# A change to a kernel

A Trainium2 kernel in raw Bass. Each change is traced through the code before it is run; then its result is given, and at the end why.

## The inputs

The reference program's inputs, by name, type and shape:

~~~text
x: float32 [16, 512, 256]
ctx_512: float32 [16, 1601, 128]
g_xattn: float32 [1]
g_ffn: float32 [1]
L0_xattn_Wk: float32 [256, 256]
L0_xattn_bk: float32 [256]
L0_xattn_Wq: float32 [256, 256]
L0_xattn_bq: float32 [256]
L0_xattn_Wv: float32 [256, 256]
L0_xattn_bv: float32 [256]
L0_xattn_Wck: float32 [128, 256]
L0_xattn_bck: float32 [256]
L0_xattn_Wcq: float32 [256, 256]
L0_xattn_bcq: float32 [256]
L0_xattn_Wcv: float32 [128, 256]
L0_xattn_bcv: float32 [256]
L0_xattn_Wp: float32 [256, 256]
L0_xattn_bp: float32 [256]
L0_ffn_Wg: float32 [256, 32]
L0_ffn_W1: float32 [32, 256, 128]
L0_ffn_W2: float32 [32, 128, 256]
L0_ffn_W3: float32 [32, 256, 128]
L0_ffn_Ws1: float32 [256, 256]
L0_ffn_Ws2: float32 [256, 256]
L0_ffn_Ws3: float32 [256, 256]
~~~

## The kernel

This version passes the check below. Parts that the changes do not touch are left out, as marked.

~~~python
from contextlib import ExitStack
import numpy as np
import concourse.bass as bass
from concourse import mybir
F32 = mybir.dt.float32
BF16 = mybir.dt.bfloat16
I32 = mybir.dt.int32
U32 = mybir.dt.uint32
ALU = mybir.AluOpType
ACT = mybir.ActivationFunctionType
AX = mybir.AxisListType
PARTS = "PFMLX"
class Event:
    def __init__(self, sem, by=1, **events):
        self.sem, self.by = sem, by
# ... lines 16 to 42 left out
    def wait_ge(self, ev, part, i, alone=False):
        key = (ev, part)
        if self.seen.get(key, -(10**9)) >= i:
            return
        self.seen[key] = i
        value = part.start(ev) + i * ev.by
        if isinstance(value, int) and value <= 0:
            return
        assert isinstance(value, int) or (ev.n["P"] + ev.n["F"] + i) > 0
        self.e.wait_ge(ev.sem, value)
        if (self.alone or alone) and not isinstance(value, int):
            self.e.sem_inc(self.spare, 1)
def limits(B):
    tokens = 512 * B
    pairs, E, GR = 4 * tokens, 32, 256
    cap = 4 * pairs // E
    stride = cap + GR
    groups = -(-((pairs + E * (GR - 1)) // GR) // 4) * 4
    dump = E * stride
    return tokens, cap, stride, groups, dump
ROW = 256 + 1 + 32
T, C, TC, CC, H, D = 512, 256, 1601, 128, 16, 16
NQ, KC = T // 128, C // 128
NCT = (TC + 127) // 128
REST = TC - 128 * (NCT - 1)
VE = D + 1
VW = 8 * VE
E, K = 32, 4
# ... lines 71 to 77 stand in the diff
    ch, r = divmod(n, SLOTS // 2)
    v, r = divmod(r, NCT + NQ)
    return (ch, v, "cross", r) if r < NCT else (ch, v, "self", r - NCT)
def shape_of(kind, kt):
    if kind == "cross":
        return (128 if kt < NCT - 1 else REST), 0, kt, T + 128 * kt
# ... lines 84 to 99 left out
ROUTE = ([("fetch",), ("soft_a",), ("soft_b",)] + [(f, k) for k in range(K) for f in ("choose_a", "choose_b")]
         + [("rank",), ("pick",), ("rows_a",), ("rows_b",)])
SCATTER = [("scatter", q, k) for q in range(NQ) for k in range(K)]
DEFERRED = ("split", "value", "shift", "outproj", "hidden", "shared")
def plan(kind):
    if kind == "P":
        return [[x] for x in [("trans", "ln1", kc) for kc in range(KC)] + split_items(0) + stack_items(0) + stack_items(1) + value_items(0)
# ... lines 107 to 114 stand in the diff
            out[at + n].append(it)
            load[at + n] += cost
    def fill(lo, hi, items, costs):
        level = (sum(costs) + sum(load[lo:hi])) / (hi - lo)
        i, due = 0, 0.0
        for n in range(lo, hi):
            due += level - load[n]
            while i < len(items) and (due >= costs[i] / 2 or n == hi - 1):
                out[n].append(items[i])
                due -= costs[i]
                i += 1
    fin, more = kind in "ML", kind in "FM"
    quad, early = HALF // 2, 6
    deal(0, (2, 3, 5, 7, 9), value_items(1), 1.35)
    deal(0, (12, 16, 20), stack_items(2), 0.0)
    deal(0, (50, 54, 58), stack_items(3), 0.0)
    if fin:
        deal(0, (8, 24, 28, 29, 30, 31, 37, 39, 40, 41), FINISH[:10], 0.9)
        deal(0, (43, 46), FINISH[10:12], 2.9)
        deal(0, (49, 50, 51, 52), FINISH[12:], 0.8)
    if more:
        deal(0, (42, 54, 47, 53, 55, 56), [("load_x",), ("load_ctx",), ("stats1",), ("norm1",)]
             + [("trans", "ln1", kc) for kc in range(KC)], 0.5)
        deal(0, (57, 60, 63, 66, 69, 72, 75), split_items(0), 1.8)
        deal(HALF, range(24, 41, 4), value_items(0), 1.35)
        deal(HALF, range(47, 66, 3), split_items(1), 1.8)
    if fin:
        deal(HALF, (9, 10, 11, 12, 13, 14, 15, 16, 17, 18, 19, 22, 23, 24, 25), ROUTE, 1.0)
        deal(HALF, range(28, 28 + len(SCATTER)), SCATTER, 0.0)
# ... lines 144 to 149 stand in the diff
    for q in range(1, 5 if more else 4):
        fill(at, quad * q - early, *max_items(q % 4))
        at = quad * q - early
        deal(at, (0, 1), [("whole", q % 4), ("shift", q % 4)], 0.3)
    return [sorted(here, key=lambda it: it[0] in DEFERRED) for here in out]
BANKS = {"trans": 1, "split": 1, "value": 1, "own": 1, "cross": 1, "rest": 1, "shift": 1, "outproj": 1, "router": 1,
         "hidden": 2, "shared": 1, "rank": 1, "spread": 2, "table": 1}
PLACES = (((0, 2), (11, 16)), ((2, 5), (16, 21)), ((5, 8), (21, 27)), ((8, 11), (27, 32)))
class Plan:
    def __init__(self, kind):
# ... lines 160 to 162 left out
        for here in self.items:
            for it in here:
                for i in range(BANKS.get(it[0], 0)):
                    self.bank[it, i], self.turn[it, i], self.number[it, i] = n % RB, self.uses[n % RB] + 1, n + 1
                    self.uses[n % RB] += 1
# ... lines 168 to 174 stand in the diff
    SCALE = 1.0 / float(np.sqrt(D))
    EPS = 1e-5
    with ExitStack() as ctx:
        def sb(name, shape, dt=F32):
            return ctx.enter_context(nc.sbuf_tensor(name, shape, dt))
# ... lines 180 to 186 left out
        wg = sb("wg", [128, KC, E])
# ... lines 188 to 198 left out
        QW, KW = 4 * 2 * T, 4 * (T + TC + 1)
        cut = lambda at, n: stacks[:, at:at + n].rearrange("p (h c) -> p h c", h=4)
# ... lines 201 to 203 left out
        SW = T + TC - 2 * 512 + 1
# ... lines 205 to 208 left out
        xt = sb("xt", [128, KC, T])
        ct = sb("ct", [128, TC])
        yg = sb("yg", [128, 2, T])
        oc = sb("oc", [128, 2, T])
        num = sb("num", [128, 2, T])
        den = sb("den", [128, 2, T])
# ... lines 215 to 220 left out
        lgt = sb("lgt", [128, NQ, E])
# ... lines 222 to 224 left out
        ps = ctx.enter_context(nc.psum_tensor("scores", [128, SB, 512], F32))
        pm = ctx.enter_context(nc.psum_tensor("ring", [128, RB, 512], F32))
        po = ctx.enter_context(nc.psum_tensor("outs", [128, 512], F32))
        xr = ct[:, 0:NQ * C].rearrange("p (q c) -> p q c", c=C)
        cnt = sb("cnt", [128, E])
        down = sb("down", [128, E])
# ... lines 231 to 237 stand in the diff
        xs = split[0][:, 0:2 * NQ * ROW].bitcast(F32)
        xs3 = xs.rearrange("p (q c) -> p q c", c=ROW)
        room = split[1][:, :].bitcast(F32)
        cuts = np.cumsum([0, K * NQ * E, K * NQ * E] + 3 * [NQ * E] + 4 * [K * NQ] + [3 * NQ, NQ * E // 2]).tolist()
        hot, pick, sm, eq, place, best, wt, rowf, ok, tot = (room[:, a:b] for a, b in zip(cuts[:10], cuts[1:11]))
        mem = room[:, cuts[10]:cuts[11]].bitcast(BF16)
# ... lines 244 to 256 stand in the diff
        spare_rows = dump + T * K
        v3 = lambda a: a.rearrange("p (q e) -> p q e", e=E)
        v4 = lambda a: a.rearrange("p (k f) -> p k f", k=K)
        by_q = lambda a: a.unsqueeze(2).broadcast_to([128, NQ, E])
        by_e = lambda a: a.unsqueeze(1).broadcast_to([128, NQ, E])
        def event(name, by=1, **n):
            return Event(ctx.enter_context(nc.semaphore(f"s_{name}")), by, **n)
# ... lines 264 to 267 left out
        ring = event("ring", **{k: p.entries for k, p in PLANS.items()})
# ... lines 269 to 279 left out
        guess = event("guess", P=1, F=1, M=2, L=1, X=1)
        ln1 = event("ln1", P=4, F=4, M=4)
        xn2 = event("xn2", M=4, L=4, X=4)
# ... lines 283 to 294 stand in the diff
        mixed = event("mixed", **each(4))
        narrow = event("narrow", 16, **each(4))
        inv_out = event("inv_out", 16, **each(4))
        spread = event("spread", 16, **each(4))
        packed = event("packed", 4 * 16, **each(4))
        scattered = event("scattered", 16, M=16, L=16, X=16)
        loaded = event("loaded", 16, P=LOADS)
# ... lines 302 to 310 left out
        xn_out = event("xn_out", 16, M=1, L=1, X=1)
        x1_out = event("x1_out", 16, M=1, L=1, X=1)
# ... lines 313 to 319 stand in the diff
            ev.n["P"] = 1
        spare = {e: ctx.enter_context(nc.semaphore(f"spare_{e}")) for e in ("pe", "act", "dve", "pool", "sp")}
        def full(eng, part, it, i=0):
            eng.wait_ge(ring, part, PLANS[part.kind].number[it, i])
        def read(eng, part, it, i=0, **how):
            p = PLANS[part.kind]
            eng.wait_ge(freed[p.bank[it, i]], part, p.turn[it, i], **how)
        def bank_of(part, it, i=0):
            return PLANS[part.kind].bank[it, i]
        def free_of(part, it, i=0):
            return freed[bank_of(part, it, i)].sem
        def split_of(ch, kind):
            i, wt_, n0, n, at = {
                "cq": (2, wcq, 0, T, 0), "q": (0, wq, 0, T, T),
                "k": (1, wk, 0, T, 0), "ck0": (3, wck, 0, 512, T),
# ... lines 335 to 340 stand in the diff
        next_of = lambda part: 0 if part.kind == "P" else part.b + 1
        shift_no = lambda part, g: 1 if part.kind == "P" else g or 4
# ... lines 343 to 345 left out
        def pe_program(eng):
# ... lines 347 to 351 left out
            def scores(part, n, pair):
                ch, v, kind, kt = slot_of(n)
                m, q0, _, k0 = shape_of(kind, kt)
                qc = 0 if kind == "cross" else T
                g = 2 * ch + v
                for p in range(2):
# ... lines 358 to 362 left out
                    eng.matmul(ps[0:m, k, q0:T], kst[g][0:KR + 2, j, k0:k0 + m],
                               qst[g][0:KR + 2, j, qc + q0:qc + T], start=True, stop=True).then_inc(scored.sem, 1)
            def weighted(part, n):
                ch, v, kind, kt = slot_of(n % SLOTS)
                m, q0, vi, _ = shape_of(kind, kt)
# ... lines 368 to 380 left out
                for j in range(4):
                    hl = 4 * v + j
                    mm = eng.matmul(po[32 * j:32 * j + 32, q0:T], vt[ch][0:m, VW * vi + VE * hl:VW * vi + VE * hl + 32],
                                    prob[0:m, n % 2, j, q0:T], start=kt == 0, stop=last)
                    if j == 3:
                        mm.then_inc(summed.sem, 1)
            def item(part, it):
# ... lines 388 to 433 left out
                elif what == "cross":
# ... lines 435 to 437 left out
                    eng.matmul(dst, qst[g][0:KR, j, 128 * qt:128 * qt + 128],
                               kst[g][0:KR, j, T + 512 * of:T + 512 * of + 512], start=True, stop=True).then_inc(ring.sem, 1)
                elif what == "rest":
# ... lines 441 to 443 left out
                    for qt in range(NQ):
                        mm = eng.matmul(dst[:, 66 * qt:66 * qt + 66], qst[g][0:KR, j, 128 * qt:128 * qt + 128],
                                        kst[g][0:KR, j, T + TC - 66:T + TC], start=True, stop=True)
                        if qt == NQ - 1:
                            mm.then_inc(ring.sem, 1)
                elif what == "own":
# ... lines 450 to 453 left out
                    eng.matmul(dst[:, 0:n], qst[g][0:KR, j, T + 128 * qt:T + n], kst[g][0:KR, j, 0:n], start=True, stop=False)
# ... lines 455 to 468 left out
                elif what == "router":
# ... lines 470 to 472 left out
                    for q in range(NQ):
                        for kc in range(KC):
                            mm = eng.matmul(dst[:, E * q:E * q + E], xt[:, kc, 128 * q:128 * q + 128], wg[:, kc, :],
# ... lines 476 to 495 left out
                elif what == "spread":
                    for i in range(2):
                        dst = take(part, it, i)
                        pe.wait_ge(copied, part, 0)
                        eng.matmul(dst[64:128, :], sel[:, :], oc[:, i, :], start=True, stop=True).then_inc(ring.sem, 1)
                elif what == "table":
                    dst = take(part, it)
                    pe.wait_ge(tabled, part, 29)
                    eng.transpose(dst[0:2 * NC2, 0:128], tab.rearrange("p k c -> p (k c)"), ident[:, :]).then_inc(ring.sem, 1)
                elif what == "rank":
                    dst = take(part, it)
                    pe.wait_ge(routed, part, 30)
                    for q in range(NQ + 1):
                        for p in range(min(q, NQ - 1) + 1):
                            mm = eng.matmul(dst[:, E * q:E * q + E], (tri if p == q else ones)[:, :], mem[:, E * p:E * p + E],
# ... lines 511 to 525 left out
                    if n or not part.first:
                        weighted(part, n - 1)
# ... lines 528 to 534 stand in the diff
            for b in range(1, B - 1):
                run(Part("M", b, B - 2))
            run(Part("L", B - 1, B - 2))
            left = Part("X", B - 1, B - 2)
            weighted(left, -1)
# ... lines 540 to 545 stand in the diff
                for p in range(2):
                    i, j = 4 * n + 2 * pair + p, 2 * pair + p
                    act.wait_ge(scored, part, i + 1)
                    act.wait_ge(summed, part, n - 1)
                    eng.activation(prob[0:m, n % 2, j, q0:T], ps[0:m, i % SB, q0:T], ACT.Exp, scale=SCALE).then_inc(exped.sem, 1)
# ... lines 551 to 617 left out
            act.wait_ge(consts, start, CONSTS)
            for g in range(4):
                flat = kst[g][KR:KR + 2, :, :].rearrange("p h c -> p (h c)")
                n = KW // 128 * 128
                eng.dma_start(flat[:, 0:n].rearrange("p (a c) -> p a c", c=128),
                              ones[0:2, :].unsqueeze(1).broadcast_to([2, n // 128, 128])).then_inc(oned.sem, 16)
                eng.dma_start(flat[:, n:KW], ones[0:2, 0:KW - n]).then_inc(oned.sem, 16)
# ... lines 625 to 631 stand in the diff
                run(Part("M", b, B - 2))
            run(Part("L", B - 1, B - 2))
            left = Part("X", B - 1, B - 2)
            outs(left, -1)
            run(left)
        def dve_program(eng):
            dve = Engine(eng, spare["dve"])
            def row_stats(part, src, which):
# ... lines 640 to 646 left out
                eng.tensor_scalar(var[:, :], mv[:, :, 1], EPS, None, ALU.add).then_inc(ln.sem, 1)
                dve.wait_ge(ln, part, at + 9)
                dve.wait_ge(newton, part, 16 * (stats_no(part, which) - 1))
                eng.tensor_scalar(rstd[:, :].bitcast(I32), var[:, :].bitcast(I32), -0.5, float(0x5F3759DF), ALU.mult, ALU.add
# ... lines 651 to 662 left out
            def tables(part):
                done = [0]
                def then(op):
                    op.then_inc(tabled.sem, 1)
                    done[0] += 1
# ... lines 668 to 677 stand in the diff
                a, o, n = gend, gtmp, 1
                while n < E:
                    then(eng.tensor_tensor(o[:, n:E], a[:, n:E], a[:, 0:E - n], ALU.add))
                    then(eng.tensor_copy(o[:, 0:n], a[:, 0:n]))
                    a, o, n = o, a, 2 * n
                last = a[:, E - 1:E]
                then(eng.tensor_scalar(gcl, gid, 1.0, last, ALU.add, ALU.min))
                then(eng.tensor_scalar(gcl, gcl, -1.0, None, ALU.add))
                then(eng.tensor_tensor(le, per(a), bc(gcl), ALU.is_le))
                then(eng.tensor_tensor(les, le, per(a), ALU.mult))
                then(eng.tensor_reduce(tab[:, 0, :], le, AX.X, ALU.add))
                then(eng.tensor_reduce(tmp[:, 0, :], les, AX.X, ALU.max))
                then(eng.tensor_tensor(tmp[:, 0, :], gcl, tmp[:, 0, :], ALU.subtract))
                then(eng.tensor_scalar(tmp[:, 0, :], tmp[:, 0, :], 256.0, None, ALU.mult))
                then(eng.tensor_scalar(tmp[:, 1, :], tab[:, 0, :], float(stride), None, ALU.mult))
                then(eng.tensor_tensor(tab[:, 1, :], tmp[:, 0, :], tmp[:, 1, :], ALU.add))
                then(eng.tensor_scalar(tmp[:, 0, :], gid, last, None, ALU.is_ge))
                then(eng.tensor_scalar(tmp[:, 1, :], tab[:, 1, :], -1.0, float(spare_rows), ALU.mult, ALU.add))
                then(eng.tensor_tensor(tmp[:, 1, :], tmp[:, 1, :], tmp[:, 0, :], ALU.mult))
                then(eng.tensor_tensor(tab[:, 1, :], tab[:, 1, :], tmp[:, 1, :], ALU.add))
            def item(part, it):
# ... lines 699 to 724 left out
                elif what == "router":
                    full(dve, part, it)
                    eng.tensor_copy(lgt[:, :, :], pm[:, bank_of(part, it), 0:E * NQ].rearrange("p (q e) -> p q e", e=E)
# ... lines 728 to 736 left out
                elif what == "soft_b":
                    dve.wait_ge(soft, part, 1)
                    step(part, 3, lambda: eng.tensor_reduce(tot[:, NQ:2 * NQ], v3(sm), AX.X, ALU.add))
# ... lines 740 to 743 left out
                    eng.tensor_scalar(xs3[:, :, C:C + 1], token[:, :].unsqueeze(2), float(T * fin_of(part)), None, ALU.add
# ... lines 745 to 763 left out
                elif what == "spread":
# ... lines 765 to 770 left out
                    dve.wait_ge(spread, part, -1)
                    eng.tensor_tensor(num[:, :, :], num[:, :, :], den[:, :, :], ALU.mult).then_inc(mixed.sem, 1)
                    dve.wait_ge(mixed, part, -1)
                    eng.tensor_tensor(yg[:, 1, :], num[:, 0, :], num[:, 1, :], ALU.add).then_inc(mixed.sem, 1)
                elif what == "table":
                    tables(part)
                    full(dve, part, it)
                    eng.tensor_copy(tabt[0:2 * NC2, :], pm[0:2 * NC2, bank_of(part, it), 0:128]).then_inc(free_of(part, it), 1)
                elif what == "rank":
# ... lines 780 to 783 left out
                    eng.tensor_tensor(cnt[:, :], cnt[:, :], src[:, E * NQ:E * NQ + E], ALU.add).then_inc(free_of(part, it), 1)
# ... lines 785 to 798 left out
            def second(part, it):
                what = it[0]
                if what == "split":
# ... lines 802 to 806 left out
                    eng.scalar_tensor_tensor(out=rest[:, no % 2, 0:n], in0=pm[:, bank_of(part, it), 0:n], scalar=bcol[:, i, ch:ch + 1],
                                             in1=first, op0=ALU.add, op1=ALU.subtract).then_inc(free_of(part, it), 1)
# ... lines 809 to 814 left out
                elif what == "value":
# ... lines 816 to 821 left out
                    for i in range(nk):
                        op = eng.tensor_tensor(
                            vt[ch][0:n, VW * (k0 + i):VW * (k0 + i + 1)].rearrange("p (h e) -> p h e", e=VE)[:, :, 0:D],
                            src[:, 128 * i:128 * i + 128].rearrange("p (h d) -> p h d", d=D),
                            (bvb if k0 >= NCT else bcvb)[0:n, cs].rearrange("p (h d) -> p h d", d=D), ALU.add)
                        if i == nk - 1:
                            op.then_inc(free_of(part, it), 1)
                elif what == "outproj":
# ... lines 830 to 832 left out
                    eng.scalar_tensor_tensor(out=xr[:, q, :], in0=pm[:, bank_of(part, it), 0:C], scalar=gates[:, 0:1], in1=xr[:, q, :],
                                             op0=ALU.mult, op1=ALU.add).then_inc(free_of(part, it), 1)
# ... lines 835 to 838 left out
                elif what == "hidden":
# ... lines 840 to 842 left out
                    eng.scalar_tensor_tensor(out=sig_g[:, 1, :], in0=sig_g[:, 0, :], scalar=1.0, in1=pm[:, bank_of(part, it), :],
                                             op0=ALU.add, op1=ALU.mult).then_inc(free_of(part, it), 1)
# ... lines 845 to 848 left out
                elif what == "shared":
# ... lines 850 to 853 left out
                    eng.scalar_tensor_tensor(out=xr[:, q, :], in0=pm[:, bank_of(part, it), 0:C], scalar=gates[:, 1:2], in1=xr[:, q, :],
                                             op0=ALU.mult, op1=ALU.add).then_inc(free_of(part, it), 1)
# ... lines 856 to 874 left out
            start = Part("P", 0, B - 2)
            item(start, ("stats1",))
# ... lines 877 to 887 stand in the diff
            for b in range(1, B - 1):
                run(Part("M", b, B - 2))
            run(Part("L", B - 1, B - 2))
            run(Part("X", B - 1, B - 2))
        def pool_program(eng):
            pool = Engine(eng, spare["pool"], alone=True)
            def inverse_root(part, which):
                at = 16 * (stats_no(part, which) - 1)
                pool.wait_ge(guess, part, stats_no(part, which))
                for i in range(4):
# ... lines 898 to 902 left out
                    eng.tensor_scalar(newt[:, :], newt[:, :], -0.5, 1.5, ALU.mult, ALU.add).then_inc(newton.sem, 1)
                    pool.wait_ge(newton, part, at + 4 * i + 3)
                    eng.tensor_tensor(rstd[:, :], rstd[:, :], newt[:, :], ALU.mult).then_inc(newton.sem, 1)
            def mask(part, n):
                ch, v, kind, kt = slot_of(n)
                if kind == "self":
                    q0 = 128 * kt
                    pool.wait_ge(exped, part, 4 * n + 4)
                    eng.affine_select(out=prob[:, n % 2, :, q0:q0 + 128], in_=prob[:, n % 2, :, q0:q0 + 128],
                                      compare_op=ALU.is_ge, fill=0.0, base=0, pattern=[[0, 4], [1, 128]],
                                      channel_multiplier=-1).then_inc(masked.sem, 1)
            def sums(part, n):
# ... lines 915 to 919 left out
                if part.kind != "X":
                    pool.wait_ge(inv_out, part, g)
                    eng.dma_start(dsum[:, :], bass.AP(oc[:, :, :].tensor, D * 2 * T, [[32 * 2 * T, 4], [32, 32], [1, 32]])
# ... lines 923 to 926 left out
            def inverses_out(part, g):
                pool.wait_ge(inverse, part, g + 1)
                pool.wait_ge(spread, part, g)
                eng.dma_start(scr["inverses"].rearrange("j (r c) -> (j r) c", c=32), dsum[:, :]).then_inc(inv_out.sem, 16)
            def inverses_in(part, g):
# ... lines 932 to 934 left out
                eng.dma_start(den[64 * v:64 * v + 64, :, :].rearrange("p a n -> p (a n)"),
                              scr["inverses"].unsqueeze(1).broadcast_to([4, D, 2 * T])).then_inc(spread.sem, 16)
            def divide(part, g):
                pool.wait_ge(packed, part, g + 1)
                pool.wait_ge(spread, part, g + 1)
# ... lines 940 to 943 left out
                eng.tensor_tensor(yg[:, g % 4 // 2, :], num[:, 0, :], num[:, 1, :], ALU.add).then_inc(mixed.sem, 1)
# ... lines 945 to 947 left out
            def item(part, it):
# ... lines 949 to 951 left out
                elif what == "bias":
                    pool.wait_ge(xr_in, part, 1)
                    for q in range(NQ):
                        eng.tensor_tensor(xr[:, q, :], xr[:, q, :], bpt[:, :], ALU.add).then_inc(biased.sem, 1)
                elif what == "scatter":
                    q, k = it[1:]
# ... lines 958 to 963 stand in the diff
            def second(part, it):
                what = it[0]
# ... lines 966 to 1004 left out
            eng.memset(ident[:, :], 0.0).then_inc(consts.sem, 1)
            eng.memset(maskb[:, :], 0.0).then_inc(consts.sem, 1)
            pool.wait_ge(consts, start, 2)
            eng.affine_select(out=ident[:, :], in_=ident[:, :], compare_op=ALU.not_equal, fill=1.0, base=0,
                              pattern=[[-1, 128]], channel_multiplier=1).then_inc(consts.sem, 1)
            eng.affine_select(out=maskb[:, :], in_=maskb[:, :], compare_op=ALU.is_ge, fill=-1e30, base=0,
                              pattern=[[-1, 128]], channel_multiplier=1).then_inc(consts.sem, 1)
            pool.wait_ge(consts, start, 3)
            eng.tensor_copy(identb[:, :], ident[:, :]).then_inc(consts.sem, 1)
            eng.memset(tri[:, :], 1.0).then_inc(consts.sem, 1)
            pool.wait_ge(consts, start, 6)
            eng.affine_select(out=tri[:, :], in_=tri[:, :], compare_op=ALU.is_gt, fill=0.0, base=0,
                              pattern=[[1, 128]], channel_multiplier=-1).then_inc(consts.sem, 1)
            eng.memset(ones[:, :], 1.0).then_inc(consts.sem, 1)
            eng.memset(cnt[:, :], 0.0).then_inc(consts.sem, 1)
            eng.iota(down[:, :], pattern=[[-1, E]], base=E, channel_multiplier=0,
                     allow_small_or_imprecise_dtypes=True).then_inc(consts.sem, 1)
            eng.iota(over[:, :], pattern=[[128, K * NQ]], base=dump, channel_multiplier=1,
# ... lines 1023 to 1035 stand in the diff
                run(Part("M", b, B - 2))
            run(Part("L", B - 1, B - 2))
            left = Part("X", B - 1, B - 2)
# ... lines 1039 to 1050 stand in the diff
            def item(part, it):
                what = it[0]
                if what == "load_x":
                    if part.fin:
                        full(sp, part, ("trans", "xn2", KC - 1))
                        sp.wait_ge(xn_out, part, 1)
                    else:
                        sp.wait_ge(ring, part, 0)
                    eng.dma_start(xa[:, :, :], x[next_of(part)].rearrange("(q p) c -> p q c", p=128)).then_inc(x_in.sem, 16)
                elif what == "load_ctx":
                    if part.kind != "P":
                        full(sp, part, value_items(1)[3])
                    if part.fin:
                        sp.wait_ge(x1_out, part, 1)
                    eng.dma_start(ct[:, :], ctx_t[next_of(part)][:, 0:TC]).then_inc(ctx_in.sem, 16)
                elif what == "stack":
                    g, kind = it[1:]
                    ch, v = divmod(g, 2)
                    dst, parts, done, c0 = {"q": (qst, QP, stacked, 0), "ck0": (kst, KP, stacked, 0),
                                            "ck3": (kst, KP, stacked_rest, 2 * T)}[kind]
                    cn = cut_cols[kind]
                    if part.kind != "P":
                        sp.wait_ge(scored, part, 4 * (NCT + NQ) * (g + 1) if ch == 0 else 0)
                    i = 1 if kind == "ck0" else 0
                    sp.wait_ge(wrote[i], part, 0 if ch else 2 if kind == "ck3" else 1)
                    for r, src in enumerate(parts):
                        eng.dma_start(dst[g][D * r:D * r + D, :, c0:c0 + cn],
                                      scr["parts"][ch, PIECES.index(kind), src][64 * v:64 * v + 64, 0:cn].rearrange(
                                          "(h d) c -> d h c", d=D)).then_inc(done[g].sem, 16)
                elif what == "xr":
                    if part.kind == "X":
                        sp.wait_ge(ring, part, 0)
                    else:
                        full(sp, part, value_items(1)[3])
                    sp.wait_ge(x1_out, part, 0)
                    eng.dma_start(xr[:, :, :], x[fin_of(part)].rearrange("(q p) c -> p q c", p=128)).then_inc(xr_in.sem, 16)
                elif what == "norm2":
                    sp.wait_ge(xn2, part, 4)
                    eng.dma_start(tiles(scr["xn"], fin_of(part)), xa[:, :, :]).then_inc(xn_out.sem, 16)
                elif what == "fetch":
                    sp.wait_ge(xn_out, part, 1)
                    for i in range(2):
                        sp.wait_ge(wrote[i], part, (2 - i) if part.more else 0)
                    if part.kind == "X":
                        sp.wait_ge(scattered, part, 0)
                    else:
                        full(sp, part, ("shared", NQ - 1))
                    eng.dma_start(xs3[:, :, 0:C], tiles(scr["xn"], fin_of(part))).then_inc(xs_in.sem, 16)
                elif what == "experts":
                    i = it[1]
                    sp.wait_ge(scored, part, 4 * (NCT + NQ) * (i + 1) if part.kind == "L" else 0)
                    for lo, hi in PLACES[i]:
                        at = 0
                        for name in ("W1", "W3"):
                            for kc in range(KC):
                                n = w[name].shape[2]
                                eng.dma_start(wall[:, lo:hi, at:at + n], w[name][lo:hi, 128 * kc:128 * kc + 128, :].rearrange(
                                    "e p c -> p e c")).then_inc(walled.sem, 16)
                                at += n
                        eng.dma_start(wall[:, lo:hi, at:at + C], w["W2"][lo:hi].rearrange("e p c -> p e c")).then_inc(walled.sem, 16)
                elif what == "table":
                    read(sp, part, it)
                    for k in range(2):
# ... lines 1114 to 1135 stand in the diff
                    ch, kind = it[1], it[2]
                    i, wt_, n0, n, at, piece, no = split_of(ch, kind)
                    cn = cut_cols[kind]
                    sp.wait_ge(low, part, no + 1)
                    if part.kind != "P":
                        for g in range(2 * ch, 2 * ch + 2):
                            sp.wait_ge((stacked_rest if kind == "ck3" else stacked)[g], part, ch)
                    eng.dma_start(scr["parts"][ch, PIECES.index(kind)][:, :, 0:cn].rearrange("k p c -> p k c"),
                                  split[piece % 2][:, :].rearrange("p (k c) -> p k c", k=3)[:, :, 0:cn]
                                  ).then_inc(wrote[piece % 2].sem, 16)
                elif what == "shift":
                    g = it[1]
                    read(sp, part, it)
                    if part.kind != "P":
                        sp.wait_ge(scored, part, 4 * (NCT + NQ) if g == 0 else 0)
# ... lines 1151 to 1153 left out
                elif what == "shared" and it[1] == NQ - 1:
                    for q in range(NQ):
                        read(sp, part, ("shared", q))
                    eng.dma_start(tiles(scr["sums0"], fin_of(part)), xr[:, :, :]).then_inc(x1_out.sem, 16)
# ... lines 1158 to 1189 left out
            sp.wait_ge(loaded, start, LOADS)
            sp.wait_ge(consts, start, CONSTS)
            run(start)
            run(Part("F", 0, B - 2))
            for b in range(1, B - 1):
                run(Part("M", b, B - 2))
            run(Part("L", B - 1, B - 2))
# ... lines 1197 to 1203 stand in the diff
        block.scalar(act_program)
        block.vector(dve_program)
        block.gpsimd(pool_program)
        block.sync(sp_program)
def build_experts(nc, B, scr, wall, table):
    E, C, H, KC, GR = 32, 256, 128, 2, 256
    tokens, cap, stride, groups, dump = limits(B)
    spare_rows = dump + T * K
    U, UW, UO = 8, 4, 4
    turns = groups // U
    with ExitStack() as ctx:
        def sb(name, shape, dt=F32):
            return ctx.enter_context(nc.sbuf_tensor(name, shape, dt))
        we = [sb(f"e_we{i}", [128, 2 * KC * H + C]) for i in range(UW)]
        ident = sb("e_ident", [128, 128])
        xin = [sb(f"e_xin{i}", [128, 2, ROW]) for i in range(U)]
        tok = [sb(f"e_tok{i}", [128, 2], I32) for i in range(U)]
# ... lines 1221 to 1226 left out
        NT = -(-groups // 128) * 128 + 4
        pt = [ctx.enter_context(nc.psum_tensor(f"e_pt{i}", [128, KC, GR], F32)) for i in range(2)]
        phd = [ctx.enter_context(nc.psum_tensor(f"e_ph{i}", [128, 2, GR], F32)) for i in range(2)]
        py = [ctx.enter_context(nc.psum_tensor(f"e_py{i}", [128, 2, C], F32)) for i in range(2)]
        def event(name, by=1, **n):
            return Event(ctx.enter_context(nc.semaphore(f"e_{name}")), by, **n)
        four = dict(F=U, M=U, X=U)
        consts = event("consts", F=2)
# ... lines 1235 to 1247 left out
        spare = {e: ctx.enter_context(nc.semaphore(f"e_spare_{e}")) for e in ("pe", "act", "dve", "pool", "sp")}
# ... lines 1249 to 1253 left out
        def pe_program(eng):
# ... lines 1255 to 1283 left out
            def run(part):
                if part.first:
                    pe.wait_ge(consts, part, 2)
# ... lines 1287 to 1296 left out
        def act_program(eng):
            act_ = Engine(eng, spare["act"])
            held = {}
# ... lines 1300 to 1304 left out
            def weights(part, g):
# ... lines 1306 to 1311 left out
                eng.copy(we[g % UW][:, :], wall[:, bass.ds(e, 1), :].rearrange("p o c -> p (o c)")).then_inc(we_done.sem, 1)
                act_.wait_ge(xin_in[g % U], part, g // U + 1)
                act_.wait_ge(evicted, part, g - (U - 1))
                eng.copy(wcol[g % U][:, :].unsqueeze(2), xin[g % U][:, :, bass.ds(e + (C + 1), 1)]).then_inc(weighed.sem, 1)
# ... lines 1316 to 1332 left out
        def dve_program(eng):
            dve = Engine(eng, spare["dve"])
            def silu(part, g):
# ... lines 1336 to 1338 left out
                eng.scalar_tensor_tensor(out=sl[i][:, :], in0=th[i][:, :], scalar=1.0, in1=phd[i][:, 0, :],
                                         op0=ALU.add, op1=ALU.mult).then_inc(silued.sem, 1)
# ... lines 1341 to 1344 left out
            def name(part, g):
# ... lines 1346 to 1348 left out
                eng.tensor_copy(tok[u][:, :].unsqueeze(2), xin[u][:, :, C:C + 1]).then_inc(named.sem, 1)
# ... lines 1350 to 1367 left out
        def pool_program(eng):
            eng.memset(ident[:, :], 0.0).then_inc(consts.sem, 1)
            eng.wait_ge(consts.sem, 1)
            eng.affine_select(out=ident[:, :], in_=ident[:, :], compare_op=ALU.not_equal, fill=1.0, base=0,
                              pattern=[[-1, 128]], channel_multiplier=1).then_inc(consts.sem, 1)
            pool = Engine(eng, spare["pool"], alone=True)
            def add(part, g):
# ... lines 1375 to 1378 left out
                for q in range(2):
                    eng.indirect_dma_start(
                        scr[f"sums{i}"], bass.IndirectOffsetOnAxis(ap=tok[u][:, q:q + 1].bitcast(U32), axis=0),
                        yo[g % UO][:, q, :], None, compute_op=ALU.add).then_inc(added[i].sem, 16)
# ... lines 1383 to 1386 left out
        def sp_program(eng):
            sp = Engine(eng, spare["sp"], alone=True)
            held = {}
            def load(part, g):
                u = g % U
                for ev in (turned, named, weighed):
                    sp.wait_ge(ev, part, g - (U - 1))
                if u % 4 == 0:
                    _, held["row"] = nc.values_load_multi_w_load_instructions(
                        table[0:1, bass.ds(U * part.b + g + NT, 4)], engines=[mybir.EngineType.SP], min_val=0, max_val=spare_rows)
                eng.dma_start(xin[u][:, :, :], scr["slots"][bass.ds(held["row"][u % 4], GR), :].rearrange("(q p) c -> p q c", p=128)
                              ).then_inc(xin_in[u].sem, 16)
            def run(part):
# ... lines 1400 to 1405 left out
                else:
                    for i in range(2):
                        sp.wait_ge(added[i], part, U // 2)
            parts(eng, run)
        block = ctx.enter_context(nc.Block())
# ... lines 1411 to 1415 left out
def build_merge(nc, B, scr, out):
    with ExitStack() as ctx:
        both = [ctx.enter_context(nc.sbuf_tensor(f"m_sums{i}", [128, B, NQ, C], F32)) for i in range(2)]
        come = [[ctx.enter_context(nc.semaphore(f"m_come{i}_{b}")) for b in range(B)] for i in range(2)]
        added = ctx.enter_context(nc.semaphore("m_added"))
        gone = ctx.enter_context(nc.semaphore("m_gone"))
        rows = lambda dram, b: dram[b * T:(b + 1) * T, :].rearrange("(p q) c -> p q c", q=NQ)
        def dve_program(eng):
            for b in range(B):
                for i in range(2):
                    eng.wait_ge(come[i][b], 16)
                eng.tensor_tensor(both[0][:, b, :, :], both[0][:, b, :, :], both[1][:, b, :, :], ALU.add).then_inc(added, 1)
        def act_program(eng):
            for b in range(B):
                eng.dma_start(both[1][:, b, :, :], rows(scr["sums1"], b)).then_inc(come[1][b], 16)
        def sp_program(eng):
            for b in range(B):
                eng.dma_start(both[0][:, b, :, :], rows(scr["sums0"], b)).then_inc(come[0][b], 16)
            for b in range(B):
                eng.wait_ge(added, b + 1)
                eng.dma_start(rows(out, b), both[0][:, b, :, :]).then_inc(gone, 16)
            eng.wait_ge(gone, 16 * B)
        block = ctx.enter_context(nc.Block())
# ... lines 1439 to 1441 left out
def build(nc, arrays, out):
    x, ctx_t = arrays["x"], arrays["ctx_t"]
    B, T, C = x.shape
    w = {k.split("_")[-1]: a for k, a in arrays.items() if k.startswith("L0_")}
    w["g_xattn"], w["g_ffn"] = arrays["g_xattn"], arrays["g_ffn"]
    E = w["Wg"].shape[1]
    tokens, cap, stride, groups, dump = limits(B)
    def dram(name, shape, dt=F32):
        return nc.dram_tensor(f"scratch_{name}", shape, dt, kind="Internal").ap()
    scr = {
        "sums0": dram("sums0", [B * T + 256, C]),
        "sums1": dram("sums1", [B * T + 256, C]),
        "xn": dram("xn", [B * T, C]),
        "inverses": dram("inverses", [4, 2 * T]),
        "parts": dram("parts", [2, 3, 3, 128, 1090], BF16),
        "slots": dram("slots", [dump + 128 * 16 + 256, ROW]),
    }
    with ExitStack() as ctx:
# ... lines 1460 to 1467 stand in the diff
    import concourse.bacc as bacc
    from concourse.bass_utils import run_bass_kernel_spmd
    nc = bacc.Bacc("TRN2", target_bir_lowering=False, num_devices=1)
    data, args = {}, {}
    for name, value in inputs.items():
        value = np.asarray(value)
        if name == "ctx_512":
            name, value = "ctx_t", value.transpose(0, 2, 1)
        data[f"in_{name}_dram"] = np.ascontiguousarray(value)
# ... lines 1477 to 1483 left out
~~~

## The check

Each version is built for the chip and then run in the instruction-level simulator with its race detector on. The run must end, and the outputs must be finite and agree with the reference within bounds. A version can fail by a data race, a semaphore race, a deadlock, NaN or inf, wrong values, a read of memory that it has not written, or a refusal by the build. The simulator fills memory that was never written with NaN and refuses most reads of bytes that still belong to an earlier tile.

## Change 1, to the kernel above

~~~diff
--- before.py
+++ after.py
@@ -71,7 +71,7 @@
 SLOTS = 2 * 2 * (NCT + NQ)
 HALF = SLOTS
 RB, SB = 4, 3
-LOADS, CONSTS = 9 + 2 + 4 + 3 + 2, 14
+LOADS, CONSTS = 9 + 2 + 4 + 3 + 2, 15
 KINDS = ("cq", "q", "k", "ck0", "ck1", "ck2", "ck3")
 PIECES = ("q", "ck0", "ck3")
 def slot_of(n):
@@ -107,8 +107,7 @@
                 + max_items(0)[0] + [("whole", 0), ("shift", 0)] + split_items(1)]
     if kind == "X":
         f = FINISH
-        return [[x] for x in f[:2] + [("spread",), ("experts", 3)] + f[2:10] + ROUTE + [("table",), ("fill", 0)] + f[10:]
-                + [("fill", 1)] + SCATTER]
+        return [[x] for x in f[:2] + [("spread",), ("experts", 3)] + f[2:10] + ROUTE + [("table",)] + f[10:] + SCATTER]
     out, load = [[] for _ in range(2 * HALF)], [0.0] * (2 * HALF)
     def deal(at, places, items, cost):
         for n, it in zip(places, items, strict=True):
@@ -144,6 +143,7 @@
     if kind == "L":
         deal(0, (36, 70, 104), [("experts", i) for i in range(3)], 0.0)
     if more:
+        deal(0, range(1, 4 * E, 4), [("blank", e) for e in range(E)], 0.0)
         deal(0, (84, 88, 92), stack_items(0), 0.0)
         deal(0, (118, 122, 126), stack_items(1), 0.0)
     at = 0
@@ -168,7 +168,7 @@
                     n += 1
         self.entries = n
 PLANS = {kind: Plan(kind) for kind in PARTS}
-def build_attention(nc, B, x, ctx_t, w, scr, stacks, wall, table):
+def build_attention(nc, B, x, ctx_t, w, scr, stacks, wall, keep, table):
     tokens, cap, stride, groups, dump = limits(B)
     QP, KP = (0, 0, 1, 1, 0, 2), (0, 1, 0, 1, 2, 0)
     KR = D * len(QP)
@@ -231,7 +231,6 @@
         over = sb("over", [128, K * NQ])
         rows = sb("rows", [128, K * NQ], I32)
         token = sb("token", [128, NQ])
-        zero = sb("zero", [128, C])
         sel = sb("sel", [128, 64])
         tri = sb("tri", [128, 128], BF16)
         ones = sb("ones", [128, 128], BF16)
@@ -244,13 +243,13 @@
         act_t, sig_t = (s[:, 0:4 * T].bitcast(F32).rearrange("p (m n) -> p m n", m=2) for s in split)
         NC2 = -(-groups // 128)
         NT = NC2 * 128 + 4
+        blank = keep[:, 0:2 * ROW].rearrange("p (q c) -> p q c", c=ROW)
         late = prob[:, :, :, :].rearrange("p a h n -> p (a h n)")
-        ends = np.cumsum([0, 2 * T, 2 * T, 2 * ROW, E, E, E, E, E, E, NC2, NC2, NC2 * E, NC2 * E, 2 * NC2, 2 * NC2, 128]).tolist()
-        act_x, sig_x, blank, ncap, firstz, gend, gtmp, gint, zrow, gid, gcl, le, les, tab, tmp, tabt = (
+        ends = np.cumsum([0, 2 * T, 2 * T, E, E, E, E, NC2, NC2, NC2 * E, NC2 * E, 2 * NC2, 2 * NC2, 128]).tolist()
+        act_x, sig_x, ncap, gend, gtmp, gint, gid, gcl, le, les, tab, tmp, tabt = (
             late[:, a:b] for a, b in zip(ends[:-1], ends[1:]))
         act_x, sig_x = (s.rearrange("p (m n) -> p m n", m=2) for s in (act_x, sig_x))
-        blank = blank.rearrange("p (q c) -> p q c", c=ROW)
-        gint, zrow, tabt = (s.bitcast(I32) for s in (gint, zrow, tabt))
+        gint, tabt = (s.bitcast(I32) for s in (gint, tabt))
         le, les = (s.rearrange("p (c e) -> p c e", e=E) for s in (le, les))
         tab, tmp = (s.rearrange("p (k c) -> p k c", c=NC2) for s in (tab, tmp))
         gates_of = lambda part: (act_x, sig_x) if part.kind == "X" else (act_t, sig_t)
@@ -283,12 +282,12 @@
         inverse = event("inverse", **each(4))
         routed = event("routed", M=40, L=40, X=40)
         tagged = event("tagged", M=2, L=2, X=2)
-        setup = event("setup", P=4)
+        setup = event("setup", P=3)
         oned = event("oned", 16, P=8)
         tabled = event("tabled", X=29)
         consts = event("consts", P=CONSTS)
         masked = event("masked", **each(16))
-        blanked = event("blanked", X=4)
+        numbered = event("numbered", X=1)
         low = event("low", P=14, F=14, M=14)
         newton = event("newton", P=16, F=16, M=32, L=16, X=16)
         biased = event("biased", M=4, L=4, X=4)
@@ -313,7 +312,7 @@
         xs_in = event("xs_in", 16, M=1, L=1, X=1)
         zeroed = event("zeroed", 16, M=1, L=1, X=1)
         walled = event("walled", 16, L=30, X=10)
-        filled = event("filled", 16, X=E + 1)
+        filled = ctx.enter_context(nc.semaphore("s_filled"))
         tab_in = event("tab_in", 16, X=2 * NC2)
         primed = [tanhed, soft, xn2, routed, biased, xr_in, xn_out, x1_out, xs_in]
         for ev in primed:
@@ -335,6 +334,8 @@
                 "ck1": (3, wck, 512, 512, 0), "ck2": (3, wck, 1024, 512, 512), "ck3": (3, wck, 1536, TC - 1536, 1024)}[kind]
             piece = 3 * ch + {"cq": 0, "q": 0, "k": 1, "ck0": 1}.get(kind, 2)
             return i, wt_, n0, n, at, piece, 7 * ch + KINDS.index(kind)
+        def cleared(batches):
+            return 2 * 16 * E * min(batches, cap // T)
         cut_cols = {"q": 2 * T, "ck0": 2 * T, "ck3": T + TC - 2 * T}
         tiles = lambda dram, b: dram[bass.ds(b * T, T), :].rearrange("(q p) c -> p q c", p=128)
         fin_of = lambda part: part.b if part.kind == "X" else part.b - 1
@@ -528,7 +529,7 @@
             start = Part("P", 0, B - 2)
             pe.wait_ge(loaded, start, LOADS)
             pe.wait_ge(consts, start, CONSTS)
-            pe.wait_ge(setup, start, 4)
+            pe.wait_ge(setup, start, 3)
             run(start)
             pe.wait_ge(oned, start, 8)
             run(Part("F", 0, B - 2))
@@ -540,6 +541,7 @@
             run(left)
         def act_program(eng):
             act = Engine(eng, spare["act"])
+            held = {}
             def exps(part, n, pair):
                 ch, v, kind, kt = slot_of(n)
                 m, q0, _, _ = shape_of(kind, kt)
@@ -625,7 +627,7 @@
             act.wait_ge(loaded, start, LOADS)
             eng.activation(gates[:, :], gates[:, :], ACT.Tanh).then_inc(gated.sem, 1)
             act.wait_ge(consts, start, CONSTS)
-            act.wait_ge(setup, start, 4)
+            act.wait_ge(setup, start, 3)
             run(start)
             run(Part("F", 0, B - 2))
             for b in range(1, B - 1):
@@ -668,10 +670,11 @@
                     dve.wait_ge(tabled, part, done[0])
                 bc = lambda v: v.unsqueeze(2).broadcast_to([128, NC2, E])
                 per = lambda v: v.unsqueeze(1).broadcast_to([128, NC2, E])
-                dve.wait_ge(blanked, part, 4)
+                dve.wait_ge(numbered, part, 1)
                 read(dve, part, ("rank",))
+                eng.wait_ge(filled, cleared(B) + 16 * E + 16)
+                then(eng.memset(table[:, :], 0))
                 then(eng.tensor_scalar(ncap, cnt[:, :], float(cap), None, ALU.min))
-                then(eng.tensor_tensor(zrow, ncap, firstz, ALU.add))
                 then(eng.tensor_scalar(gint, ncap, 255.0, None, ALU.add))
                 then(eng.tensor_scalar(gint, gint, 8, None, ALU.arith_shift_right))
                 then(eng.tensor_copy(gend, gint))
@@ -877,11 +880,10 @@
             item(start, ("norm1",))
             for c in range(2):
                 eng.memset(vt[c][:, :], 1.0).then_inc(setup.sem, 1)
-            eng.memset(table[:, :], 0).then_inc(setup.sem, 1)
             dve.wait_ge(loaded, start, LOADS)
             dve.wait_ge(gated, start, 1)
             eng.tensor_scalar(bpt[:, :], bpt[:, :], gates[:, 0:1], None, ALU.mult).then_inc(setup.sem, 1)
-            dve.wait_ge(setup, start, 4)
+            dve.wait_ge(setup, start, 3)
             dve.wait_ge(consts, start, CONSTS)
             run(start)
             run(Part("F", 0, B - 2))
@@ -958,6 +960,8 @@
                     pool.wait_ge(routed, part, 40)
                     pool.wait_ge(xs_in, part, 1)
                     pool.wait_ge(tagged, part, 2)
+                    if q == k == 0:
+                        eng.wait_ge(filled, cleared(fin_of(part) + 1))
                     eng.indirect_dma_start(
                         scr["slots"], bass.IndirectOffsetOnAxis(ap=rows[:, NQ * k + q:NQ * k + q + 1].bitcast(U32), axis=0),
                         xs[:, ROW * q:ROW * q + ROW], None).then_inc(scattered.sem, 16)
@@ -1023,13 +1027,15 @@
                      allow_small_or_imprecise_dtypes=True).then_inc(consts.sem, 1)
             eng.iota(token[:, :], pattern=[[128, NQ]], base=0, channel_multiplier=1,
                      allow_small_or_imprecise_dtypes=True).then_inc(consts.sem, 1)
-            eng.memset(zero[:, :], 0.0).then_inc(consts.sem, 1)
+            eng.memset(blank[:, :, 0:C], 0.0).then_inc(consts.sem, 1)
+            eng.iota(blank[:, :, C:], pattern=[[128, 2], [0, 1 + E]], base=tokens, channel_multiplier=1,
+                     allow_small_or_imprecise_dtypes=True).then_inc(consts.sem, 1)
             eng.tensor_copy(sel[:, :].rearrange("p (j d) -> p j d", d=D),
                             ident[:, :].rearrange("p (j c) -> p j c", c=32)[:, :, D:D + 1].broadcast_to([128, 4, D])
                             ).then_inc(consts.sem, 1)
             pool.wait_ge(consts, start, CONSTS)
             pool.wait_ge(loaded, start, LOADS)
-            pool.wait_ge(setup, start, 4)
+            pool.wait_ge(setup, start, 3)
             run(start)
             run(Part("F", 0, B - 2))
             for b in range(1, B - 1):
@@ -1039,12 +1045,7 @@
             sums(left, -1)
             pool.wait_ge(summed, left, 0)
             eng.iota(gid, pattern=[[128, NC2]], base=0, channel_multiplier=1,
-                     allow_small_or_imprecise_dtypes=True).then_inc(blanked.sem, 1)
-            eng.iota(firstz, pattern=[[stride, E]], base=0, channel_multiplier=0,
-                     allow_small_or_imprecise_dtypes=True).then_inc(blanked.sem, 1)
-            eng.memset(blank[:, :, 0:C], 0.0).then_inc(blanked.sem, 1)
-            eng.iota(blank[:, :, C:], pattern=[[128, 2], [0, 1 + E]], base=tokens, channel_multiplier=1,
-                     allow_small_or_imprecise_dtypes=True).then_inc(blanked.sem, 1)
+                     allow_small_or_imprecise_dtypes=True).then_inc(numbered.sem, 1)
             run(left)
         def sp_program(eng):
             sp = Engine(eng, spare["sp"], alone=True)
@@ -1114,22 +1115,17 @@
                         for c in range(NC2):
                             at = (1, NT)[k] + 128 * c
                             eng.dma_start(table[0:1, at:at + 128], tabt[NC2 * k + c:NC2 * k + c + 1, :]).then_inc(tab_in.sem, 16)
-                elif what == "fill":
-                    half = it[1]
-                    sp.wait_ge(tabled, part, 2)
-                    sp.wait_ge(blanked, part, 4)
-                    for e in range(E // 2 * half, E // 2 * (half + 1)):
-                        if e % 8 == 0:
-                            _, ends_at = nc.values_load_multi_w_load_instructions(
-                                zrow[0:1, e:e + 8], engines=[mybir.EngineType.SP], min_val=0, max_val=dump - 1)
-                        fill(scr["slots"][bass.ds(ends_at[e % 8], 256), :])
-                    if half:
-                        fill(scr["slots"][spare_rows:spare_rows + 256, :])
+                elif what == "blank" and part.b <= cap // T:
+                    at = it[1] * stride + T * part.b
+                    for h in range(2 if part.b < cap // T else 1):
+                        eng.dma_start(scr["slots"][at + 256 * h:at + 256 * h + 256, :].rearrange("(q p) c -> p q c", p=128),
+                                      blank[:, :, :]).then_inc(filled, 16)
+                    if part.b == cap // T and it[1] == E - 1:
+                        eng.dma_start(scr["slots"][spare_rows:spare_rows + 256, :].rearrange("(q p) c -> p q c", p=128),
+                                      blank[:, :, :]).then_inc(filled, 16)
                 elif what == "rows_b":
-                    eng.dma_start(tiles(scr["sums1"], fin_of(part)), zero[:, :].unsqueeze(1).broadcast_to([128, NQ, C])
+                    eng.dma_start(tiles(scr["sums1"], fin_of(part)), blank[:, 0, 0:C].unsqueeze(1).broadcast_to([128, NQ, C])
                                   ).then_inc(zeroed.sem, 16)
-            def fill(rows):
-                eng.dma_start(rows.rearrange("(q p) c -> p q c", p=128), blank[:, :, :]).then_inc(filled.sem, 16)
             def second(part, it):
                 what = it[0]
                 if what == "split" and it[2] in PIECES:
@@ -1197,7 +1193,7 @@
             left = Part("X", B - 1, B - 2)
             run(left)
             for ev, n in ((x1_out, 1), (xn_out, 1), (zeroed, 1), (scattered, 16), (walled, 10),
-                          (filled, E + 1), (tab_in, 2 * NC2)):
+                          (tab_in, 2 * NC2)):
                 sp.wait_ge(ev, left, n)
         block = ctx.enter_context(nc.Block())
         block.tensor(pe_program)
@@ -1460,8 +1456,10 @@
         TC, W = ctx_t.shape[2], 4 * 128 + C
         stacks = ctx.enter_context(nc.sbuf_tensor("stacks", [128, 2 * 8 * (3 * T + TC + 1)], BF16))
         wall = stacks[:, 0:2 * E * W].bitcast(F32).rearrange("p (e n) -> p e n", e=E)
-        table = ctx.enter_context(nc.sbuf_tensor("table", [1, 2 * (-(-groups // 128) * 128 + 4)], I32))
-        build_attention(nc, B, x, ctx_t, w, scr, stacks, wall, table)
+        entries = 2 * (-(-groups // 128) * 128 + 4)
+        keep = ctx.enter_context(nc.sbuf_tensor("keep", [128, max(2 * ROW, C + entries)], F32))
+        table = keep[0:1, C:C + entries].bitcast(I32)
+        build_attention(nc, B, x, ctx_t, w, scr, stacks, wall, keep, table)
         build_experts(nc, B, scr, wall, table)
     build_merge(nc, B, scr, out)
 def kernel(**inputs):
~~~

### Trace

1. Hunks in order.
 - CONSTS goes 14 to 15.
 - Plan X drops both ("fill", ·) items.
 - Plans F and M gain 32 ("blank", e) items at places 1, 5, … 125.
 - `build_attention` takes `keep`, and the `zero` buffer goes.
 - `blank` moves from `late` into `keep[:, 0:2*ROW]`; `firstz` and `zrow` vanish.
 - `setup` goes 4 to 3, and `blanked` becomes `numbered` (X=1).
 - `filled` becomes a bare semaphore, with the new helper `cleared`.
 - ACT gains an unused `held`.
 - `tables` waits on `filled` and does the `table` memset.
 - The DVE prologue loses that memset.
 - Pool waits on `filled` before the first scatter of a part, and builds `blank` in its prologue.
 - SP issues the blanks, `rows_b` reads `blank`, and the final SP wait on `filled` goes.
 - `table` becomes a slice of `keep`.

2. Counts of `consts`. One increment goes (the memset of `zero`), and two arrive (memset and iota of `blank`), so 14 becomes 15. The earlier waits at 2, 3 and 6 come before these lines. `setup`: two `vt` memsets and one `bpt` scale make 3, and all the printed waits say 3. `tabled`: the `zrow` add goes and the `table` memset arrives, so 29 stands; the only user of `tabled` at 2 outside DVE's own `then` was the removed fill. `numbered`: one iota, and DVE waits for 1. These counts agree.

3. Is `blank` written before it is read? Pool writes columns 0:C with zeros and C: with the iota. The two writes are disjoint, and both increment `consts`. SP runs `sp.wait_ge(consts, start, CONSTS)` before `run(start)`, and blanks exist only from F on. The iota has the pattern, base and multiplier of the removed one, so the contents are unchanged. The memset and iota target SBUF, legal for Pool.

4. Does `table` overlap `blank`? ROW is 289, so `blank` spans columns 0..577 of all partitions, while `table` spans columns 256.. of partition 0. They share bytes on partition 0. The table memset sits behind `eng.wait_ge(filled, cleared(B) + 16 * E + 16)`. With even B of at least 4, cap = 256B and cap // T = B/2. Parts 0..B/2-1 issue 64 DMAs each, 1024 counts per part, so 1024·B/2. Part B/2 issues 32 more plus the spare, 512 + 16. `cleared(B)` is 1024·B/2, so the awaited value is the exact total. No subset of DMAs can reach it, and every read of `blank` as fill source is finished. `rows_b` reads `blank[:, 0, 0:C]`, columns 0..255, which `table` never touches. That overlap is safe. An odd B would leave counts and rows different, but nothing shown suggests one.

5. Is `table` complete for the experts? The memset is the first `then` of `tables`; SP's table DMAs follow `read(sp, part, it)` of the DVE's `tabt` copy, which comes after it on DVE, and `then` waits on `tabled`. The removed final wait on `filled` is covered, since DVE waits for the total before SP can pass `tab_in`.

6. Coverage of rows. stride = 256B + 256. For expert e, part b writes rows e·stride + 512b for 512 rows, and part B/2 writes 256 rows starting at 256B: the region ends at stride. Rows after the count are therefore blank in advance. A batch f adds at most 512 rows to one expert, so its scatter reaches at most position 512(f+1)-1, and the blanks of part f+1 start at 512(f+1). Those blanks are disjoint from it; blanks of parts 0..f must have landed first.

7. Does the scatter's wait establish that? The line is `eng.wait_ge(filled, cleared(fin_of(part) + 1))`. In part M with b=1, fin is 0 and the value is 2·16·32·1 = 1024. F issues 32·2 = 64 DMAs, giving 1024. But M b=1 also issues blanks, at places 1, 5, 9, … , each `then_inc(filled, 16)` twice. Scatter items sit at HALF + 28 = 68 + 28 = 96 onward. Before place 96 the SP program has blanks at 1, 5, … 93, which is 24 experts or 48 DMAs, up to 768 counts on the same semaphore.

8. Does anything hold those M blanks until the F blanks have finished? The printed branch `elif what == "blank" and part.b <= cap // T:` contains no wait. SP's neighbouring waits (`scored`, `wrote`, `stacked`, `ring`) name other semaphores and never cover `filled`. The only waits on `filled` are the Pool one at place 96 and the DVE one in X. So F's 64th blank can be in flight while M's first blanks have posted: 63·16 + 16 = 1024 with one F blank missing.

9. Would queue order save it? All blanks come from SP. The Trainium skill's page "DMA: Bandwidth & Descriptors" says completion is not FIFO per issuing engine, and that two DMAs in flight sharing one semaphore let a wait pass on the later one's early engine increments, before the earlier has landed. Here k is 16 on SBUF's 128 partitions, and each engine posts its own +1, so mixed partial counts are exactly that case. Time makes it improbable in practice, as F's last blank is at place 125 and the scatter is most of a part later; but time is no order.

10. Middle trip: with b = B/2, fin = B/2 - 1, value 1024·B/2, and part B/2's own 32 or 33 blanks count too. Same mixture. For b above B/2 + 1, the value stays 1024·B/2 while the total is 528 larger, so later increments can again stand in for earlier ones. Only the X wait is exact. Thus every scatter gate up to the end is one that different increments can meet.

11. What follows from an early pass: Pool's indirect write into `scr["slots"]` could be overwritten by a late blank of the same rows, a write-after-write race as a consequence. The wait itself is the first thing at fault.

12. Remaining places. Space: `zero` (1,024 bytes) goes, and `keep` replaces `table`, a growth of about 1 KiB. `deal` has 32 places for 32 items, the last 125 below 136. No cycle appears: the blanks wait on nothing, and in M b=1 Pool's 1024 is already issued by F.

13. Weighing. Certain on code: the `filled` waits before scatters share a semaphore with unordered later blank DMAs. That is a semaphore race, ranked ahead of the data race on `slots`. What could save the version is a checker that takes one queue's DMAs as completing in order. The forecast is failure by a semaphore race.

Verdict before the run: it fails with a semaphore race (chance of passing: 30 in 100).

### Result

The version passed the check. It also gave the right result on a Trainium2 chip.

## Why change 1 passed

A near version failed with a data race:

~~~text
RaceCondition: Single-core race (core 0)
WRITE(keep) without proper synchronization with prior op WRITE(keep) which is DVE instruction #17, but this WRITE is only synchronized with DVE instructions through #10.
Prior Instruction I-38248 : DVE Memset out=[dt.int32@keep_set+256:[[776, 1], [1, 520]]] mode=Const constant=0  update:S[s_setup]++1
Current Instruction I-52049 :  PL Memset out=[dt.float32@keep_set:[[776, 128], [289, 2], [1, 256]]] mode=Const constant=0  update:S[s_consts]++1
~~~

From that version to this one (the hunks that bear on the fault; 5 others are left out):

~~~diff
--- before.py
+++ after.py
@@ -673,4 +673,6 @@
                 dve.wait_ge(numbered, part, 1)
                 read(dve, part, ("rank",))
+                eng.wait_ge(filled, cleared(B) + 16 * E + 16)
+                then(eng.memset(table[:, :], 0))
                 then(eng.tensor_scalar(ncap, cnt[:, :], float(cap), None, ALU.min))
                 then(eng.tensor_scalar(gint, ncap, 255.0, None, ALU.add))
@@ -879,9 +881,8 @@
             for c in range(2):
                 eng.memset(vt[c][:, :], 1.0).then_inc(setup.sem, 1)
-            eng.memset(table[:, :], 0).then_inc(setup.sem, 1)
             dve.wait_ge(loaded, start, LOADS)
             dve.wait_ge(gated, start, 1)
             eng.tensor_scalar(bpt[:, :], bpt[:, :], gates[:, 0:1], None, ALU.mult).then_inc(setup.sem, 1)
-            dve.wait_ge(setup, start, 4)
+            dve.wait_ge(setup, start, 3)
             dve.wait_ge(consts, start, CONSTS)
             run(start)
@@ -1111,5 +1112,4 @@
                 elif what == "table":
                     read(sp, part, it)
-                    eng.wait_ge(filled, cleared(B) + 16 * E + 16)
                     for k in range(2):
                         for c in range(NC2):
~~~

The riskiest place is the shared buffer. `blank` is `keep[:, 0:2 * ROW]` (columns 0 to 577) and `table` is `keep[0:1, C:C + entries]`. The message shows 520 entries in rows of 776, so `table` takes columns 256 to 775 of partition 0.

In the near version the DVE prologue zeroed `table` and incremented `s_setup`, while Pool's memset of `blank` incremented `s_consts`. Both wrote columns 289 to 544 of partition 0, and nothing ordered I-38248 before I-52049. The message names that pair. Its `filled` wait stood before SP's table DMAs and could not order the memset.

Here the memset is in `tables`, behind `eng.wait_ge(filled, cleared(B) + 16 * E + 16)`. For even B of at least 4 that is the whole sum, 1024·B/2 + 512 + 16, so every blank DMA has landed. The blanks were issued after SP's wait on `consts`, so Pool's writes are ordered too.

The scatter's shared count is also closed. Pool first waits for `xs_in`, whose 128-partition `fetch` SP issues after the earlier parts' blanks. The Trainium skill's DMA page says each engine's increment is a strongly ordered write, landing after all that engine's earlier writes. At k = 16, a full `xs_in` therefore implies those blanks landed. Which rule the checker used is not shown.

The trace in hindsight. Steps 8 and 9 went wrong. Step 8 took "The only waits on `filled` are the Pool one at place 96 and the DVE one in X" as if only a wait on that semaphore could order the blanks. Three lines above the added wait stands `pool.wait_ge(xs_in, part, 1)`, and `fetch` is dealt at HALF + 9 on the same SP queue, after the previous part's last blank at place 125.

Step 9 cited non-FIFO completion but left out the same page's strongly ordered increment. Its k of 16 holds for the fetch as well: both the blanks and the fetch have a slowest dim of 128, so all 16 engines serve each. The earlier blanks' increments have thus arrived before the wait is tested, so the conclusions of steps 10 and 11 fall with it. The counts in step 7 are right, but they show no race. Step 13 was wrong to call the semaphore race "Certain on code".

Step 10 also has a slip: the total already exceeds the awaited value by 528 from b = B/2 + 1, not only above it. Steps 4 and 5 rightly closed the overlap of `table` and `blank`.

To carry over. When a DMA count on a shared semaphore seems reachable by later DMAs, check the waits beside it for a later full-count DMA on the same queue and the same engines before calling a race. When two buffers are merged into one, re-order every early initialising write to the shared bytes.
